# Rewrite of how the attention stage's natural-layout score tile issues its TensorE instructions

A Trainium2 kernel in raw Bass, reviewed for correctness before it was run.

## The reference

~~~python
import numpy as np
import jax
import jax.numpy as jnp
def _softmax(x, axis=-1):
    return jax.nn.softmax(x, axis=axis)
def _gelu(x):
    return jax.nn.gelu(x, approximate=True)
def _silu(x):
    return jax.nn.silu(x)
def _sigmoid(x):
    return jax.nn.sigmoid(x)
def _layernorm(x, axis=-1, eps=1e-05):
    m = jnp.mean(x, axis=axis, keepdims=True)
    v = jnp.var(x, axis=axis, keepdims=True)
    return (x - m) / jnp.sqrt(v + eps)
def _scatter_add(tgt, idx, src, axis=0):
    return tgt.at[idx].add(src)
def _segment_sum(src, seg, n):
    return jax.ops.segment_sum(src, seg, n)
kernel_name = 'mk_seq_postln_d1_jaxref_r8_3568e0'
def setup_inputs(seed: int=0):
    np.random.seed(seed)
    _w = jnp.asarray
    def _L0_attn_setup():
        import jax, jax.numpy as jnp
        import numpy as np
        D_MODEL = 128
        N_HEADS = 16
        D_K = D_MODEL // N_HEADS
        MAX_POS = 64
        ATT_SPAN = MAX_POS
        B, T = (4, 128)
        SCALE_FACTOR = 3
        def _heads(y):
            b, t, _ = y.shape
            return y.reshape(b, t, N_HEADS, D_K).transpose(0, 2, 1, 3)
        key = jax.random.key(seed)
        ks = jax.random.split(key, 16)
        init = lambda k, shape: jax.random.normal(k, shape, dtype=jnp.float32) * 0.02
        inp = {'x': jax.random.normal(ks[0], (B, T, D_MODEL), dtype=jnp.float32), 'Wq': init(ks[1], (D_MODEL, D_MODEL)), 'bq': jnp.zeros((D_MODEL,), jnp.float32), 'Wk': init(ks[2], (D_MODEL, D_MODEL)), 'bk': jnp.zeros((D_MODEL,), jnp.float32), 'Wv': init(ks[3], (D_MODEL, D_MODEL)), 'bv': jnp.zeros((D_MODEL,), jnp.float32), 'Wo': init(ks[4], (D_MODEL, D_MODEL)), 'bo': jnp.zeros((D_MODEL,), jnp.float32), 'Wpk': init(ks[5], (D_MODEL, D_MODEL)), 'bpk': jnp.zeros((D_MODEL,), jnp.float32), 'Wpq': init(ks[6], (D_MODEL, D_MODEL)), 'bpq': jnp.zeros((D_MODEL,), jnp.float32), 'rel_emb': init(ks[7], (2 * ATT_SPAN, D_MODEL))}
        return inp
    _L0_attn_in = _L0_attn_setup()
    def _L0_ffn_setup():
        import jax, jax.numpy as jnp
        import numpy as np
        DIM = 128
        HID = 256
        OUT = 128
        NE = 8
        TOPK = 2
        def _xavier(key, shape):
            fan_in, fan_out = (shape[-2], shape[-1])
            lim = jnp.sqrt(6.0 / (fan_in + fan_out))
            return jax.random.uniform(key, shape, jnp.float32, -lim, lim)
        key = jax.random.key(seed)
        ks = jax.random.split(key, 8)
        X = jax.random.normal(ks[0], (4, 128, DIM), jnp.float32)
        W1 = _xavier(ks[1], (NE, DIM, HID))
        W3 = _xavier(ks[2], (NE, DIM, HID))
        W2 = _xavier(ks[3], (NE, HID, OUT))
        b1 = jnp.zeros((NE, HID), jnp.float32)
        b3 = jnp.zeros((NE, HID), jnp.float32)
        b2 = jnp.zeros((NE, OUT), jnp.float32)
        Wg = _xavier(ks[4], (DIM, NE))
        bg = jnp.zeros((NE,), jnp.float32)
        Wf = _xavier(ks[5], (OUT, OUT))
        bf = jnp.zeros((OUT,), jnp.float32)
        return {'X': X, 'W1': W1, 'b1': b1, 'W3': W3, 'b3': b3, 'W2': W2, 'b2': b2, 'Wg': Wg, 'bg': bg, 'Wf': Wf, 'bf': bf}
    _L0_ffn_in = _L0_ffn_setup()
    _d = {'L0_attn_x': _L0_attn_in['x'], 'L0_attn_Wq': _L0_attn_in['Wq'], 'L0_attn_bq': _L0_attn_in['bq'], 'L0_attn_Wk': _L0_attn_in['Wk'], 'L0_attn_bk': _L0_attn_in['bk'], 'L0_attn_Wv': _L0_attn_in['Wv'], 'L0_attn_bv': _L0_attn_in['bv'], 'L0_attn_Wo': _L0_attn_in['Wo'], 'L0_attn_bo': _L0_attn_in['bo'], 'L0_attn_Wpk': _L0_attn_in['Wpk'], 'L0_attn_bpk': _L0_attn_in['bpk'], 'L0_attn_Wpq': _L0_attn_in['Wpq'], 'L0_attn_bpq': _L0_attn_in['bpq'], 'L0_attn_rel_emb': _L0_attn_in['rel_emb'], 'L0_ffn_W1': _L0_ffn_in['W1'], 'L0_ffn_b1': _L0_ffn_in['b1'], 'L0_ffn_W3': _L0_ffn_in['W3'], 'L0_ffn_b3': _L0_ffn_in['b3'], 'L0_ffn_W2': _L0_ffn_in['W2'], 'L0_ffn_b2': _L0_ffn_in['b2'], 'L0_ffn_Wg': _L0_ffn_in['Wg'], 'L0_ffn_bg': _L0_ffn_in['bg'], 'L0_ffn_Wf': _L0_ffn_in['Wf'], 'L0_ffn_bf': _L0_ffn_in['bf']}
    _x0 = _d['L0_attn_x']
    _d['L0_attn_x'] = jax.random.normal(jax.random.fold_in(jax.random.key(seed), 1), (2, 1024, 128), dtype=_x0.dtype)
    del _x0
    return _d
def reference(L0_attn_x, L0_attn_Wq, L0_attn_bq, L0_attn_Wk, L0_attn_bk, L0_attn_Wv, L0_attn_bv, L0_attn_Wo, L0_attn_bo, L0_attn_Wpk, L0_attn_bpk, L0_attn_Wpq, L0_attn_bpq, L0_attn_rel_emb, L0_ffn_W1, L0_ffn_b1, L0_ffn_W3, L0_ffn_b3, L0_ffn_W2, L0_ffn_b2, L0_ffn_Wg, L0_ffn_bg, L0_ffn_Wf, L0_ffn_bf):
    def _L0_attn_ref(x, Wq, bq, Wk, bk, Wv, bv, Wo, bo, Wpk, bpk, Wpq, bpq, rel_emb):
        import jax, jax.numpy as jnp
        import numpy as np
        D_MODEL = 128
        N_HEADS = 16
        D_K = D_MODEL // N_HEADS
        MAX_POS = 64
        ATT_SPAN = MAX_POS
        B, T = (4, 128)
        SCALE_FACTOR = 3
        def _heads(y):
            b, t, _ = y.shape
            return y.reshape(b, t, N_HEADS, D_K).transpose(0, 2, 1, 3)
        b, t, c = x.shape
        scale = 1.0 / jnp.sqrt(jnp.asarray(D_K * SCALE_FACTOR, x.dtype))
        Q = _heads(x @ Wq.T + bq)
        K = _heads(x @ Wk.T + bk)
        V = _heads(x @ Wv.T + bv)
        rel = jnp.arange(t)[None, :] - jnp.arange(t)[:, None]
        rel_pos = jnp.clip(rel + ATT_SPAN, 0, 2 * ATT_SPAN - 1)
        p2c_pos = jnp.clip(-rel + ATT_SPAN, 0, 2 * ATT_SPAN - 1)
        scores = jnp.einsum('bhqd,bhkd->bhqk', Q, K) * scale
        pos_key = (rel_emb @ Wpk.T + bpk).reshape(2 * ATT_SPAN, N_HEADS, D_K)
        c2p = jnp.einsum('bhqd,shd->bhqs', Q, pos_key) * scale
        c2p = jnp.take_along_axis(c2p, rel_pos[None, None, :, :], axis=-1)
        pos_query = (rel_emb @ Wpq.T + bpq).reshape(2 * ATT_SPAN, N_HEADS, D_K)
        p2c = jnp.einsum('bhkd,shd->bhks', K, pos_query) * scale
        p2c = jnp.take_along_axis(p2c, p2c_pos[None, None, :, :], axis=-1)
        p2c = jnp.swapaxes(p2c, -1, -2)
        scores = scores + c2p + p2c
        probs = jax.nn.softmax(scores, axis=-1)
        ctx = jnp.einsum('bhqk,bhkd->bhqd', probs, V)
        ctx = ctx.transpose(0, 2, 1, 3).reshape(b, t, c)
        return ctx @ Wo.T + bo
    def _L0_ffn_ref(X, W1, b1, W3, b3, W2, b2, Wg, bg, Wf, bf):
        import jax, jax.numpy as jnp
        import numpy as np
        DIM = 128
        HID = 256
        OUT = 128
        NE = 8
        TOPK = 2
        def _xavier(key, shape):
            fan_in, fan_out = (shape[-2], shape[-1])
            lim = jnp.sqrt(6.0 / (fan_in + fan_out))
            return jax.random.uniform(key, shape, jnp.float32, -lim, lim)
        gating = jax.nn.softmax(X @ Wg + bg, axis=-1)
        top_k_indices = jnp.argsort(gating, axis=-1)[..., -TOPK:]
        h1 = jnp.einsum('bsd,edh->bseh', X, W1) + b1
        h3 = jnp.einsum('bsd,edh->bseh', X, W3) + b3
        h = jax.nn.silu(h1 * h3)
        expert_outputs = jnp.einsum('bseh,eho->bseo', h, W2) + b2
        topk_out = jnp.take_along_axis(expert_outputs, top_k_indices[..., None], axis=2)
        topk_w = jnp.take_along_axis(gating, top_k_indices, axis=-1)
        mixed = jnp.sum(topk_w[..., None] * topk_out, axis=2)
        return mixed @ Wf + bf
    x = L0_attn_x
    x = _layernorm(x + _L0_attn_ref(x, L0_attn_Wq, L0_attn_bq, L0_attn_Wk, L0_attn_bk, L0_attn_Wv, L0_attn_bv, L0_attn_Wo, L0_attn_bo, L0_attn_Wpk, L0_attn_bpk, L0_attn_Wpq, L0_attn_bpq, L0_attn_rel_emb), axis=-1)
    x = _layernorm(x + _L0_ffn_ref(x, L0_ffn_W1, L0_ffn_b1, L0_ffn_W3, L0_ffn_b3, L0_ffn_W2, L0_ffn_b2, L0_ffn_Wg, L0_ffn_bg, L0_ffn_Wf, L0_ffn_bf), axis=-1)
    return x
_drawn_inputs = setup_inputs
def setup_inputs(seed=0):
    import zlib
    import numpy as np
    out = dict(_drawn_inputs(seed))
    spreads = {'L0_attn_bq': (0.0, 0.8),
     'L0_attn_bk': (0.0, 0.8),
     'L0_attn_bv': (0.0, 0.1),
     'L0_attn_bo': (0.0, 0.1),
     'L0_attn_bpk': (0.0, 0.8),
     'L0_attn_bpq': (0.0, 0.8),
     'L0_ffn_b1': (0.0, 0.273),
     'L0_ffn_b3': (0.0, 0.277),
     'L0_ffn_b2': (0.0, 0.1),
     'L0_ffn_bg': (0.0, 0.1),
     'L0_ffn_bf': (0.0, 0.1)}
    factors = {'L0_attn_Wq': 8.0,
     'L0_attn_Wk': 8.0,
     'L0_attn_Wv': 8.0,
     'L0_attn_Wpk': 8.0,
     'L0_attn_Wpq': 8.0,
     'L0_attn_rel_emb': 8.0}
    for name, (base, spread) in spreads.items():
        noise = np.random.default_rng([zlib.crc32(name.encode()), seed]).standard_normal(out[name].shape)
        drawn = base * np.exp(spread * noise) if base else spread * noise
        out[name] = jnp.asarray(drawn.astype(out[name].dtype))
    for name, factor in factors.items():
        out[name] = (out[name] * factor).astype(out[name].dtype)
    return out
~~~

## The kernel before

This version passed the check below.

Parts that the change does not touch are left out, as marked.

~~~python
import concourse.bass as bass
from concourse import mybir
from contextlib import ExitStack
F32 = mybir.dt.float32
BF16 = mybir.dt.bfloat16
F32R = mybir.dt.float32r
ALU = mybir.AluOpType
ACT = mybir.ActivationFunctionType
AX_X = mybir.AxisListType.X
B, T, D = 2, 1024, 128
H, DK = 16, 8
P = 128
NT = T // P
UNITS = B * H
S = 128
HALF = S // 2
ROWS = 48
NEAR = 3 * P
QH = 512
SCALE = 1.0 / 24.0 ** 0.5
LOW = -3.0e38
NE, HID = 8, 256
EPS = 1e-5
B_L, A_L, B_R, A_R, BASE_ROWS, M_ROW, T_ROWS = 48, 51, 54, 57, 60, 64, 66
Q_ORDER, K_ORDER = (0, 0, 0, 1, 1, 2), (0, 1, 2, 0, 1, 0)
SLOTS_BEFORE, SLOTS_AFTER = 2, 2
WARM_UP = 80
# ... lines 28 to 46 left out
def prologue(nc, a, scr, keep):
    ctx = ExitStack()
    with ctx:
        def sb(name, shape, dt=F32):
            return ctx.enter_context(nc.sbuf_tensor(name, shape, dt))
        def sem(name):
            return ctx.enter_context(nc.semaphore(name))
# ... lines 54 to 76 left out
        ps = [ctx.enter_context(nc.psum_tensor(f"pp{i}", [P, QH], F32)) for i in range(8)]
# ... lines 78 to 89 left out
        CHUNKS = [(0, 0), (1, 0), (0, 1), (2, 0), (1, 1)]
# ... lines 91 to 96 left out
        def _(sp):
# ... lines 98 to 133 left out
            for dst in (keep["kst"][B_R:B_R + 6, :, 0, :], keep["kst"][B_L:B_L + 6, :, 1, :],
                        keep["qst"][BASE_ROWS:M_ROW, :, :]):
                rows = dst.shape[0]
                sp.dma_start(dst, zrow[0:rows, :].unsqueeze(1).to_broadcast([rows, 4, T])).then_inc(keep["rows_in"], 16)
            sp.wait_ge(stored, 16 * (1 + 6))
        @block.gpsimd
        def _(pool):
# ... lines 141 to 145 left out
            nc.gpsimd.affine_select(out=turn[:], in_=turn[:], compare_op=ALU.not_equal, fill=1.0,
                                    base=0, pattern=[[1, S]], channel_multiplier=1).then_inc(turned, 1)
            nc.gpsimd.memset(keep["ident"][:], 0.0).then_inc(masks, 1)
            pool.wait_ge(masks, 1)
            nc.gpsimd.affine_select(out=keep["ident"][:], in_=keep["ident"][:], compare_op=ALU.not_equal, fill=1.0,
                                    base=0, pattern=[[-1, P]], channel_multiplier=1).then_inc(ident_ready, 1)
            nc.gpsimd.memset(zeros[:], 0.0).then_inc(zero_ready, 1)
# ... lines 153 to 176 left out
            pool.wait_ge(tab_in, 16 * 6)
        @block.tensor
        def _(pe):
            pe.wait_ge(ident_ready, 1)
# ... lines 181 to 185 left out
            for g in range(4):
                pe.wait_ge(x_in, 64)
                o = bank()
                for i in range(4):
                    last = nc.tensor.transpose(o[:, i * P:(i + 1) * P], x_sb[:, 4 * g + i, :], keep["ident"][:])
                last.then_inc(pe_bank, 1)
                step += 1
            pe.wait_ge(w_in, 7 * 16)
            pe.wait_ge(turned, 3)
            for g in range(2):
                o = bank()
                for i in range(4):
                    src = rel_sb[:] if g == 1 and i >= 2 else w_sb[:, 4 * g + i, :]
                    perm = turn[:] if g == 1 and i == 3 else keep["ident"][:]
                    last = nc.tensor.transpose(o[:, i * P:(i + 1) * P], src, perm)
                last.then_inc(pe_bank, 1)
                step += 1
            def project(bb):
                nonlocal step
                for which in range(2):
                    for g in (2 * bb, 2 * bb + 1):
                        o = bank()
                        nc.tensor.matmul(o[:], wT[:, which, :], xT[:, g * QH:(g + 1) * QH], start=True, stop=True)\
                            .then_inc(pe_bank, 1)
                        step += 1
            pe.wait_ge(copied, QK0)
            project(0)
            o = bank()
            nc.tensor.matmul(o[:, 0:S], wT[:, 3, :], relT[:, 0, :], start=True, stop=True)
            nc.tensor.matmul(o[:, S:2 * S], wT[:, 4, :], relT[:, 1, :], start=True, stop=True).then_inc(pe_bank, 1)
            step += 1
            project(1)
            pe.wait_ge(ends_set, 1)
            pe.wait_ge(copied, FAR_AT)
            for g in range(2):
                o = bank()
                for bb in range(B):
                    for which in range(2):
                        r0 = 4 * H * bb + 2 * H * which
                        last = nc.tensor.matmul(o[r0:r0 + 2 * H, :], ends[:, which, :],
                                                qk[:, which, bb * T + g * QH:bb * T + (g + 1) * QH],
                                                start=True, stop=True)
                last.then_inc(pe_bank, 1)
                step += 1
            for g in range(4):
                o = bank()
                for i in range(4):
                    last = nc.tensor.matmul(o[:, i * P:(i + 1) * P], xT[:, (4 * g + i) * P:(4 * g + i + 1) * P],
                                            wT[:, 2, :], start=True, stop=True)
                last.then_inc(pe_bank, 1)
                step += 1
# ... lines 237 to 242 left out
        def _(act):
            copies = [0]
            def evacuate(step):
                act.wait_ge(pe_bank, step + 1)
                o = ps[step % 8]
                if step < 4:
                    nc.scalar.activation(xT[:, step * QH:(step + 1) * QH], o[:], ACT.Copy).then_inc(copied, 1)
                elif step == 4:
                    nc.scalar.activation(wT[:, 0:4, :].rearrange("p a b -> p (a b)"), o[:], ACT.Copy).then_inc(copied, 1)
# ... lines 252 to 259 left out
                elif step < FAR_AT:
                    bb, i = (0, step - QK0) if step < POS else (1, step - QK1)
                    which, g = i // 2, 2 * bb + i % 2
                    nc.scalar.activation(qk[:, which, g * QH:(g + 1) * QH], o[:], ACT.Identity,
                                         bias=bias[:, which:which + 1]).then_inc(copied, 1)
                else:
                    g = step - FAR_AT
                    nc.scalar.activation(far[:, g * QH:(g + 1) * QH], o[:], ACT.Copy).then_inc(copied, 1)
                copies[0] += 1
            def first(c):
# ... lines 270 to 299 left out
        def _(v):
# ... lines 301 to 342 left out
            for g in range(4):
                v.wait_ge(pe_bank, V_AT + g + 1)
                nc.vector.tensor_tensor(keep["v"][:, 4 * g:4 * g + 4, :],
                                        ps[(V_AT + g) % 8][:].rearrange("p (t d) -> p t d", d=D),
                                        bv_row[:].unsqueeze(1).to_broadcast([P, 4, D]), ALU.add).then_inc(v_done, 1)
def attention(nc, a, scr, keep):
    ctx = ExitStack()
    with ctx:
        def sb(name, shape, dt=F32):
            return ctx.enter_context(nc.sbuf_tensor(name, shape, dt))
        def sem(name):
            return ctx.enter_context(nc.semaphore(name))
        ident, identb = keep["ident"], keep["identb"]
        tab = keep["tab"]
        qst, kst = ([keep[n][:, i] for i in range(4)] for n in ("qst", "kst"))
# ... lines 358 to 367 left out
        mrow = sb("mrow", [2 * NT, P], BF16)
        pvs = [sb(f"pvs{i}", [P, QH]) for i in range(2)]
        m_hat = sb("m_hat", [P, NT])
        csum = sb("csum", [P, NT, DK + 1])
        crec = sb("crec", [P, NT])
        nat = [ctx.enter_context(nc.psum_tensor(f"nat{i}", [P, T], F32)) for i in range(2)]
        tps = [ctx.enter_context(nc.psum_tensor(f"tps{i}", [P, QH], F32)) for i in range(2)]
        pv = ctx.enter_context(nc.psum_tensor("pv", [P, QH], F32))
        misc = ctx.enter_context(nc.psum_tensor("misc", [P, QH], F32))
# ... lines 377 to 392 left out
        LOADS = 3 + 3 + 2 + 2
        RAW_LOADS = 6
# ... lines 395 to 399 left out
        FAR = [sum(len(far_pieces(t)) for t in range(n)) for n in range(NT + 1)]
# ... lines 401 to 409 left out
        PV_AT = {5: (1, 0), 7: (1, 1), 1: (2, 2), 3: (2, 3)}
        FIN_AT = 4
        MT_AT = 1
        RAW_AT = {2: 0, 3: 1, 5: 2, 6: 3}
        EARLY = SLOTS_BEFORE
        SUB_AT = {0: (0, 1), 1: (2, 3), 2: (4, 5), 3: (6, 7)}
# ... lines 416 to 439 left out
                    for kind, dst in enumerate((qst[i][A_L:A_L + 3], qst[i][A_R:A_R + 3], kst[i][B_L:B_L + 3, 0],
                                                kst[i][B_R:B_R + 3, 1])):
                        row = ((u // H) * 4 + kind) * H + u % H
                        sp.dma_start(dst, bass.AP(scr["far"], row * 3 * T, [[T, 3], [1, T]])).then_inc(done, 16)
                u = s + 1
                if unit(u):
                    i = u % 2
                    ring = i * 2 * NT * P * 2 * S
                    if u >= 2:
                        sp.wait_ge(skew_in[i], 32 * (u // 2))
                    for kind in range(2):
                        if u == 0:
                            sp.wait_ge(rel_early, kind + 1)
                        else:
                            sp.wait_ge(rel_done, rel_count(u, kind))
                        dst = bass.AP(scr["ring"], ring + kind * NT * P * 2 * S, [[2 * S, P], [P * 2 * S, NT], [1, S]])
                        sp.dma_start(dst, raw[i][:, kind, :, :]).then_inc(skew_out[kind], 16)
                    if u >= 2:
                        sp.wait_ge(near_done, NT * (u - 1))
                        sp.wait_ge(nat_done, NT * (u - 1))
                    for kind in range(2):
                        sp.wait_ge(skew_out[kind], 16 * (u + 1))
                        src = bass.AP(scr["ring"], ring + kind * NT * P * 2 * S,
                                      [[2 * S - 1, P], [P * 2 * S, NT], [1, 2 * S]])
                        sp.dma_start(skew[i][:, kind, :, HALF:HALF + 2 * S], src).then_inc(skew_in[i], 16)
        @block.gpsimd
        def _(pool):
            for i in range(2):
                for c in (0, NEAR - HALF):
                    nc.gpsimd.memset(skew[i][:, :, :, c:c + HALF].rearrange("p a t c -> p (a t) c"), 0.0)\
                        .then_inc(zeroed, 1)
            for i in range(2):
                nc.gpsimd.memset(vst[i][:], 0.0).then_inc(v_zero, 1)
            pool.wait_ge(v_zero, 2)
            for i in range(2):
                nc.gpsimd.memset(vst[i][:, :, DK:DK + 1], 1.0).then_inc(v_ones, 1)
            def set_v(u):
                if u >= 2:
                    pool.wait_ge(pv_done, 4 * (u - 1))
                else:
                    pool.wait_ge(v_ones, 2)
                b, h = u // H, u % H
                nc.gpsimd.tensor_copy(vst[u % 2][:, :, 0:DK], keep["v"][:, b * NT:(b + 1) * NT, h * DK:(h + 1) * DK])\
                    .then_inc(v_set, 1)
            for s in slots():
                u = s + 2
                if not unit(u):
                    if unit(s):
                        set_v(s)
                    if s == UNITS:
                        nc.gpsimd.tensor_tensor(keep["xb"][:], keep["xb"][:],
                                                keep["bo_row"][:].unsqueeze(1).to_broadcast([P, B * NT, D]),
                                                ALU.add).then_inc(xb_done, 1)
                    continue
                r = raw[u % 2]
                for kind in range(2):
                    if kind == 1 and unit(s):
                        set_v(s)
                    if u == 0:
                        continue
                    pool.wait_ge(raw_copied, 4 * u + 2 * kind + 2)
                    if rel_count(u, kind) >= 2:
                        pool.wait_ge(rel_done, rel_count(u, kind) - 1)
                    mask, col = ((keep["cmask"], S - 1), (keep["pmask"], 0))[kind]
                    for t in range(NT):
                        last = nc.gpsimd.tensor_scalar(fix[:, t, :], mask[:], r[:, kind, t, col:col + 1], 0.0,
                                                       ALU.mult, ALU.add)
                    last.then_inc(fix_done, 1)
                    pool.wait_ge(fix_done, rel_count(u, kind))
                    nc.gpsimd.tensor_tensor(r[:, kind], r[:, kind], fix[:], ALU.subtract).then_inc(rel_done, 1)
        @block.tensor
        def _(pe):
            def natural(u, t):
                n = NT * u + t
                if n == 0:
                    pe.wait_ge(zeroed, 4)
                    pe.wait_ge(keep["rows_in"], 16 * 3)
                if t == 0:
                    pe.wait_ge(unit_in[u % 4], 16 * LOADS * (u // 4 + 1))
                    if u == 0:
                        for _ in range(WARM_UP):
                            nc.tensor.matmul(nat[0][:, 0:2 * S], identb[:], keep["cmask"][:].bitcast(BF16),
                                             start=True, stop=True)
                    pe.wait_ge(skew_in[u % 2], 32 * (u // 2 + 1))
                if n >= 2:
                    pe.wait_ge(near_done, n - 1)
                    pe.wait_ge(far_done, FAR[NT] * ((n - 2) // NT) + FAR[(n - 2) % NT + 1])
                o, q, k = nat[t % 2], qst[u % 4], kst[u % 4]
                pk = skew[u % 2][:, 1]
                edge = min(t * P + HALF, T)
                jobs = []
                for side, c0, c1 in ((0, 0, edge), (1, edge, T)):
                    for b0 in (0, QH):
                        l, r = max(c0, b0), min(c1, b0 + QH)
                        if r > l:
                            jobs.append((b0, l, lambda st_, l=l, r=r, side=side: nc.tensor.matmul(
                                o[:, l:r], q[0:BASE_ROWS, t * P:(t + 1) * P], k[0:BASE_ROWS, side, l:r],
                                start=st_, stop=False, skip_group_check=True)))
                for kt, p1, x0 in ((t - 1, P, 2 * P), (t, P, P), (t + 1, HALF, 0)):
                    if 0 <= kt < NT:
                        c = kt * P
                        jobs.append((c // QH * QH, c, lambda st_, kt=kt, p1=p1, x0=x0, c=c: nc.tensor.matmul(
                            o[:, c:c + p1], pk[0:p1, kt, x0:x0 + P], ident[0:p1, 0:p1],
                            start=False, stop=True, is_transpose=True, skip_group_check=True)))
                seen = set()
                for b0, _, job in jobs:
                    last = job(b0 not in seen)
                    seen.add(b0)
                last.then_inc(nat_done, 1)
            def transposed(u, n):
                kt, half = n // 2, n % 2
                g = 16 * u + n
                if g >= 2:
                    pe.wait_ge(exp_done, g - 1)
                elif g == 0:
                    pe.wait_ge(raw_copied, 4 * EARLY)
                pe.wait_ge(sub_done, NT * u + min(NT, kt + 2))
                o, q, k = tps[n % 2], qst[u % 4], kst[u % 4]
                G = near[u % 2]
                h0, h1 = half * QH, (half + 1) * QH
                first, last = True, None
                n0, n1 = max(h0, (kt - 1) * P), min(h1, kt * P + P + HALF)
                for side, c0, c1 in ((1, h0, min(h1, (kt - 1) * P)), (0, max(h0, kt * P + P + HALF), h1)):
                    if c1 > c0:
                        last = nc.tensor.matmul(o[:, c0 - h0:c1 - h0], k[0:T_ROWS, side, kt * P:(kt + 1) * P],
                                                q[0:T_ROWS, c0:c1], start=first, stop=False, skip_group_check=True)
                        first = False
                if n1 > n0:
                    for qt, p1, x0 in ((kt - 1, P, 2 * P), (kt, P, P), (kt + 1, HALF, 0)):
                        c = qt * P
                        if h0 <= c < h1 and 0 <= qt < NT:
                            last = nc.tensor.matmul(o[:, c - h0:c - h0 + p1], G[0:p1, qt, x0:x0 + P],
                                                    ident[0:p1, 0:p1], start=first, stop=True,
                                                    is_transpose=True, skip_group_check=True)
                            first = False
                last.then_inc(t_done, 1)
            for s in slots():
                for t in range(NT):
                    if unit(s):
                        natural(s, t)
                    if t == MT_AT and unit(s - 1):
                        u = s - 1
                        pe.wait_ge(m_done, u + 1)
                        if unit(s + 1):
                            pe.wait_ge(raw_copied, 4 * (s + 2))
                        elif unit(s - 3):
                            pe.wait_ge(fin_done, s - 2)
                        nc.tensor.transpose(misc_b[0:2 * NT, 0:P], mparts[:].rearrange("p a t -> p (a t)"), identb[:])\
                            .then_inc(mT_done, 1)
                    u, tiles = t_tiles(s, t)
                    if tiles and tiles[0] == 0:
                        pe.wait_ge(m_rows, 16 * (u + 1))
                    for n in tiles:
                        transposed(u, n)
                    if t in PV_AT:
                        lag, g = PV_AT[t]
                        u = s - lag
                        if unit(u):
                            pe.wait_ge(exp_done, 16 * u + 4 * g + 4)
                            if g == 0:
                                pe.wait_ge(v_set, u + 1)
                            if g == 0 and u >= 1:
                                pe.wait_ge(pv_copied, u)
                            for j in range(4):
                                last = nc.tensor.matmul(pv[32 * j:32 * j + 32, :], vst[u % 2][:, 2 * g + j // 2, :],
                                                        probs[:, 4 * g + j, :], start=g == 0, stop=g == 3)
                            last.then_inc(pv_done, 1)
                    if t == FIN_AT and unit(s - 2):
                        u = s - 2
                        pe.wait_ge(pv_copied, u + 1)
                        if unit(s + 2):
                            pe.wait_ge(raw_copied, 4 * (s + 2) + 2)
                        elif unit(s - 1):
                            pe.wait_ge(m_copied, s)
                        else:
                            pe.wait_ge(fin_done, u)
                        for i in range(4):
                            last = nc.tensor.transpose(misc[:, i * P:(i + 1) * P], pvs[u % 2][:, i * P:(i + 1) * P], ident[:])
                        last.then_inc(finT_done, 1)
                    if t in RAW_AT and unit(s + 2):
                        u, r = s + 2, RAW_AT[t]
                        kind, half = r // 2, r % 2
                        if r == 0:
                            pe.wait_ge(raw_in[u % 2], 16 * RAW_LOADS * (u // 2 + 1))
                        bank = (misc, tps[0], tps[1], pv)[r] if u < EARLY else misc
                        if u < EARLY:
                            if u >= 1:
                                pe.wait_ge(raw_copied, 4 * (u - 1) + r + 1)
                        elif r == 0 and unit(s - 1):
                            pe.wait_ge(m_copied, s)
                        elif r == 2 and unit(s - 2):
                            pe.wait_ge(fin_done, s - 1)
                        else:
                            pe.wait_ge(raw_copied, 4 * u + r)
                        for i in range(4):
                            tt = 4 * half + i
                            lhs = (rawq, rawk)[kind][u % 2][:, tt * P:(tt + 1) * P]
                            last = nc.tensor.matmul(bank[:, i * P:(i + 1) * P], lhs, tab[:, kind, u % H, :],
                                                    start=True, stop=True)
                        last.then_inc(raw_done, 1)
        @block.scalar
# ... lines 641 to 680 left out
        def _(v):
# ... lines 682 to 699 left out
            def finish(u):
                v.wait_ge(finT_done, u + 1)
                nc.vector.tensor_reduce(csum[:].rearrange("p (h t) n -> p h t n", h=2),
                                        misc[:].rearrange("p (t r h n) -> p h t n r", t=4, r=2, h=2)[:, :, :, 0:DK + 1, :],
                                        AX_X, ALU.add).then_inc(fin_step, 1)
                v.wait_ge(fin_step, 2 * u + 1)
                nc.vector.reciprocal(crec[:], csum[:, :, DK]).then_inc(fin_step, 1)
# ... lines 707 to 711 left out
            for s in slots():
                for t in range(NT):
                    if unit(s):
# ... lines 715 to 722 left out
                        lo, hi = near_cols(t)
                        x0 = lo - (t - 1) * P
                        x1 = x0 + hi - lo
                        nc.vector.tensor_tensor_reduce(out=near[u % 2][:, t, x0:x1], in0=nat[t % 2][:, lo:hi],
                                                       in1=skew[u % 2][:, 0, t, x0:x1], scale=1.0, scalar=LOW,
                                                       op0=ALU.add, op1=ALU.max,
                                                       accum_out=st[:, t, 0:1]).then_inc(near_done, 1)
                        for piece, c0, c1 in far_pieces(t):
# ... lines 731 to 734 left out
                    if t in SUB_AT and unit(s - 1):
# ... lines 736 to 738 left out
                        for i in SUB_AT[t]:
                            lo, hi = near_cols(i)
                            g = near[u % 2][:, i, lo - (i - 1) * P:hi - (i - 1) * P]
                            nc.vector.tensor_scalar(g, g, m_hat[:, i:i + 1], None, ALU.add).then_inc(sub_done, 1)
                if unit(s):
                    v.wait_ge(near_done, NT * (s + 1))
# ... lines 745 to 752 left out
                    v.wait_ge(m_done, s + 1)
                    nc.vector.tensor_tensor(m_hat[:], mparts[:, 0, :], mparts[:, 1, :], ALU.add).then_inc(m_hat_done, 1)
def ffn(nc, a, keep, out):
    ctx = ExitStack()
    NTOK = B * NT
    GROUPS = NTOK // 4
    GATE = 5
    FIRST_DOWN = GATE + 8
    HS = FIRST_DOWN + 2
    with ctx:
        def sb(name, shape, dt=F32):
            return ctx.enter_context(nc.sbuf_tensor(name, shape, dt))
        def sem(name):
            return ctx.enter_context(nc.semaphore(name))
        ident = keep["ident"]
        w1 = sb("w1", [P, NE, HID])
        w3 = sb("w3", [P, NE, HID])
# ... lines 770 to 796 left out
        acc = keep["v"]
        h3b = [sb(f"h3b{i}", [P, QH]) for i in range(2)]
        hg = [sb(f"hg{i}", [P, QH]) for i in range(2)]
        hs = [keep["probs"][:, i] for i in range(HS)]
        epsc = sb("epsc", [P, 1])
        warm = sb("warm", [P, 1])
        ps = [ctx.enter_context(nc.psum_tensor(f"pf{i}", [P, QH], F32)) for i in range(8)]
        UP = 5
        DOWN, SIDE = (5, 6), 7
# ... lines 806 to 817 left out
        PER_GROUP = 2 * NE
        LAST = len(units) - 1
        entries = []
        for g in range(GROUPS):
            for e in (0, 1, 2, 3, 4, NE, 5, 6, 7):
                n = PER_GROUP * g + (12 if e == NE else 2 * e + 3)
                entries.append((g, e, max(n, FIRST_DOWN + len(entries))))
        ENTRY = {(g, e): k for k, (g, e, _) in enumerate(entries)}
        NEXT_X1 = {0: 1, 2: 2, 3: 3}
        MIXT_AT, FINAL_AT, OUT_AT = PER_GROUP + 7, PER_GROUP + 9, PER_GROUP + 10
        ROOTS_AT = LAST - 4
# ... lines 829 to 854 left out
        def _(pool):
# ... lines 856 to 876 left out
            for i in range(NTOK):
                nc.gpsimd.tensor_scalar(b2diag[:, i, :], b2rep[:], tile_mask[:, i:i + 1], 0.0, ALU.mult, ALU.add)\
                    .then_inc(bd, 1)
            pool.wait_ge(wf_in, 32)
            pool.wait_ge(x1_done, 4 * GROUPS)
            pool.wait_ge(x1T, GROUPS)
            nc.gpsimd.tensor_tensor(x1[:], x1[:], bf[:].unsqueeze(1).to_broadcast([P, NTOK, D]), ALU.add)\
                .then_inc(x1_bf, 1)
            for g in range(GROUPS - 1):
                pool.wait_ge(rr2, g + 1)
                for i in range(4 * g, 4 * g + 4):
                    nc.gpsimd.tensor_scalar(y[:, i, :], y[:, i, :], mv[:, i, 0:1], rstd[:, i:i + 1],
                                            ALU.subtract, ALU.mult).then_inc(od_first, 1)
        @block.tensor
        def _(pe):
            def transposes(g, src, bank, done):
                for i in range(4):
                    last = nc.tensor.transpose(ps[bank][:, i * P:(i + 1) * P], src[:, 4 * g + i, :], ident[:])
                last.then_inc(done, 1)
            def project(g):
                pe.wait_ge(ctxT_c, g + 1)
                for i in range(4):
                    last = nc.tensor.matmul(ps[4 + g][:, i * P:(i + 1) * P], xT[:, 4 * g + i, :], keep["woT"][:],
                                            start=True, stop=True)
                last.then_inc(proj, 1)
            def down_entry(k):
# ... lines 903 to 906 left out
                if e == NE:
                    last = nc.tensor.matmul(o[:], gwT[:], b2diag[:, 4 * g:4 * g + 4, :], start=True, stop=True)
                else:
                    m = PER_GROUP * g + 2 * e
                    pe.wait_ge(hsd, m + 2)
                    for i in range(4):
                        for c in range(2):
                            last = nc.tensor.matmul(o[:, i * P:(i + 1) * P], hs[(m + c) % HS][:, i * P:(i + 1) * P],
                                                    w2[:, e, c, :], start=c == 0, stop=c == 1)
                last.then_inc(down, 1)
# ... lines 917 to 919 left out
            def final(g, bank):
                pe.wait_ge(mixT_c, g + 1)
                for i in range(4):
                    last = nc.tensor.matmul(ps[bank][:, i * P:(i + 1) * P], xT[:, 4 * g + i, :], wf[:],
                                            start=True, stop=True)
                last.then_inc(fin, 1)
            transposes(0, keep["ctx"], 0, ctxT)
# ... lines 927 to 937 left out
            for n, (g, e, c) in enumerate(units):
# ... lines 939 to 945 left out
                for j, w_h, w_l in ((2 * n, w3_hi, w3_lo), (2 * n + 1, w1_hi, w1_lo)):
# ... lines 947 to 951 left out
                    o, cols = ps[j % UP], slice(c * P, (c + 1) * P)
                    nc.tensor.matmul(o[:], w_h[:, e, cols], x_h, start=True, stop=False)
                    nc.tensor.matmul(o[:], w_l[:, e, cols], x_h, start=False, stop=False)
                    if n == 0:
                        pe.wait_ge(x_lo_first, 1)
                    nc.tensor.matmul(o[:], w_h[:, e, cols], x_l, start=False, stop=True).then_inc(up, 1)
                if n in NEXT_X1:
                    m = NEXT_X1[n]
# ... lines 960 to 965 left out
                if n == GATE - 1:
                    pe.wait_ge(w_gate, 32)
                    pe.wait_ge(x1T_c, GROUPS)
                    for i in range(NTOK):
                        last = nc.tensor.matmul(ps[SIDE][:, i * NE:(i + 1) * NE], xT[:, i, :], wg[:], start=True, stop=True)
                    last.then_inc(lg, 1)
                    pe.wait_ge(w2_in, 16)
                if n == FIRST_DOWN:
                    pe.wait_ge(gwd, 1)
                    nc.tensor.transpose(ps[SIDE][:, 0:P], gw[:].rearrange("p t e -> p (t e)"), ident[:]).then_inc(gwTd, 1)
                if n == entries[ENTRY[0, NE]][2]:
                    pe.wait_ge(gwTc, 1)
# ... lines 978 to 1064 left out
        def _(v):
# ... lines 1066 to 1080 left out
            def residual(g):
                v.wait_ge(proj, g + 1)
                nc.vector.tensor_tensor(y[:, 4 * g:4 * g + 4, :].rearrange("p t d -> p (t d)"), ps[4 + g][:],
                                        keep["xb"][:, 4 * g:4 * g + 4, :].rearrange("p t d -> p (t d)"),
                                        ALU.add).then_inc(yadd, 1)
                v.wait_ge(yadd, g + 1)
                norm_stats(g, rs)
            def mix(k):
# ... lines 1089 to 1093 left out
                if e == NE:
                    whole = acc[:, 4 * g:4 * g + 4, :].rearrange("p t d -> p (t d)")
                    nc.vector.tensor_tensor(whole, o[:], whole, ALU.add).then_inc(mixed, 4)
                    return
                for i in range(4):
# ... lines 1099 to 1102 left out
                    else:
                        nc.vector.scalar_tensor_tensor(out=acc[:, tt, :], in0=o[:, i * P:(i + 1) * P],
                                                       scalar=gw[:, tt, e:e + 1], in1=acc[:, tt, :],
                                                       op0=ALU.mult, op1=ALU.add).then_inc(mixed, 1)
            def output_stats(g, bank):
                v.wait_ge(fin, g + 1)
                if g == 0:
                    v.wait_ge(x1_bf, 1)
                nc.vector.tensor_tensor(y[:, 4 * g:4 * g + 4, :].rearrange("p t d -> p (t d)"), ps[bank][:],
                                        x1[:, 4 * g:4 * g + 4, :].rearrange("p t d -> p (t d)"), ALU.add).then_inc(fy, 1)
                v.wait_ge(fy, g + 1)
                norm_stats(g, rs2)
# ... lines 1115 to 1130 left out
            one_over(3, rt, rr)
            fl = lambda x: x[:].rearrange("p t e f -> p t (e f)")
            k = 0
            for n, (g, e, c) in enumerate(units):
# ... lines 1135 to 1138 left out
                nc.vector.scalar_tensor_tensor(out=hg[n % 2][:], in0=ps[(2 * n + 1) % UP][:], scalar=b1[:, e, c:c + 1],
                                               in1=h3b[n % 2][:], op0=ALU.add, op1=ALU.mult).then_inc(hgd, 1)
                if n in (0, 1):
                    first_norm(2 + n)
                if n == GATE:
                    v.wait_ge(lg, 1)
                    nc.vector.tensor_tensor(logit[:], ps[SIDE][:, 0:NTOK * NE].rearrange("p (t e) -> p t e", e=NE),
                                            bg[:].unsqueeze(1).to_broadcast([P, NTOK, NE]), ALU.add).then_inc(lgc, 1)
                    v.wait_ge(lgc, 1)
                    step(nc.vector.tensor_reduce(gmax[:], logit[:], AX_X, ALU.max))
                    nc.vector.tensor_tensor(logit[:], logit[:], gmax[:].unsqueeze(2).to_broadcast([P, NTOK, NE]),
                                            ALU.subtract).then_inc(glog, 1)
                if n == GATE + 1:
                    v.wait_ge(gexp, 1)
                    step(nc.vector.tensor_reduce(gmax[:], gate[:], AX_X, ALU.add))
                    step(nc.vector.reciprocal(gmax[:], gmax[:]))
                    step(nc.vector.tensor_tensor(gate[:], gate[:], gmax[:].unsqueeze(2).to_broadcast([P, NTOK, NE]),
# ... lines 1156 to 1164 left out
                if n == GATE + 3:
                    step(nc.vector.tensor_tensor(fl(beats), fl(beats), fl(ties), ALU.add))
                if n == GATE + 4:
                    step(nc.vector.tensor_reduce(rank[:], beats[:], AX_X, ALU.add))
                    step(nc.vector.tensor_scalar(rank[:], rank[:], 1.5, None, ALU.is_lt))
                    nc.vector.tensor_tensor(gw[:], gate[:], rank[:], ALU.mult).then_inc(gwd, 1)
# ... lines 1171 to 1187 left out
NAMES = ["L0_attn_x", "L0_attn_Wq", "L0_attn_bq", "L0_attn_Wk", "L0_attn_bk", "L0_attn_Wv", "L0_attn_bv",
# ... lines 1189 to 1191 left out
def build(nc, a, out):
    scr = {
        "qparts": nc.dram_tensor("qparts", [UNITS, 3, DK, T], BF16, kind="Internal"),
        "kparts": nc.dram_tensor("kparts", [UNITS, 3, DK, T], BF16, kind="Internal"),
        "far": nc.dram_tensor("far_rows", [P, 3, T], BF16, kind="Internal"),
        "tab": nc.dram_tensor("pos_parts", [3, P, 2 * S], BF16, kind="Internal"),
        "ring": nc.dram_tensor("skew_ring", [2, 2, NT * P, 2 * S], F32, kind="Internal"),
    }
    ctx = ExitStack()
    with ctx:
        keep = {}
        for name, shape, dt in (("ident", [P, P], F32), ("identb", [P, P], BF16), ("cmask", [P, S], F32),
# ... lines 1204 to 1207 left out
            keep[name] = ctx.enter_context(nc.sbuf_tensor(name, shape, dt))
        keep["probs"] = ctx.enter_context(nc.sbuf_tensor("probs", [P, 16, QH], F32))
        stacks = ExitStack()
        with stacks:
            keep["tab"] = stacks.enter_context(nc.sbuf_tensor("tab", [ROWS, 2, H, S], BF16))
            keep["qst"] = stacks.enter_context(nc.sbuf_tensor("qst", [T_ROWS, 4, T], BF16))
            keep["kst"] = stacks.enter_context(nc.sbuf_tensor("kst", [T_ROWS, 4, 2, T], BF16))
            for name in ("rawq", "rawk"):
                keep[name] = [stacks.enter_context(nc.sbuf_tensor(f"{name}{i}", [ROWS, T], BF16)) for i in range(2)]
            keep["parts_stored"] = [stacks.enter_context(nc.semaphore(f"parts_stored{b}")) for b in range(B)]
            keep["far_stored"] = stacks.enter_context(nc.semaphore("far_stored"))
            keep["rows_in"] = stacks.enter_context(nc.semaphore("rows_in"))
            keep["raw_in"] = [stacks.enter_context(nc.semaphore(f"raw_in{i}")) for i in range(2)]
# ... lines 1221 to 1223 left out
def kernel(**inputs):
    import numpy as np
    import concourse.bacc as bacc
    from concourse.bass_utils import run_bass_kernel_spmd
    nc = bacc.Bacc("TRN2", target_bir_lowering=False, num_devices=1)
    arrays, args = {}, {}
    for name in NAMES:
        x = np.ascontiguousarray(inputs[name])
        arrays[f"in_{name}"] = x
        args[name] = nc.dram_tensor(f"in_{name}", x.shape, mybir.dt.from_np(x.dtype), kind="ExternalInput").ap()
    out = nc.dram_tensor("out_0_dram", (B, T, D), F32, kind="ExternalOutput").ap()
# ... lines 1235 to 1237 left out
~~~

## The change

The `natural` helper fills one 128-row score tile: content and far-position matmuls over all 1024 key columns, then transposes that add the near p2c band. The earlier version collected deferred jobs in a list and replayed them with a start flag per PSUM bank. This version issues each instruction where it is described and keeps a set of the banks already started. The aim is simpler code that produces the same instruction stream.

~~~diff
--- before.py
+++ after.py
@@ -526,26 +526,21 @@
                     pe.wait_ge(far_done, FAR[NT] * ((n - 2) // NT) + FAR[(n - 2) % NT + 1])
                 o, q, k = nat[t % 2], qst[u % 4], kst[u % 4]
                 pk = skew[u % 2][:, 1]
                 edge = min(t * P + HALF, T)
-                jobs = []
+                started = set()
                 for side, c0, c1 in ((0, 0, edge), (1, edge, T)):
                     for b0 in (0, QH):
                         l, r = max(c0, b0), min(c1, b0 + QH)
                         if r > l:
-                            jobs.append((b0, l, lambda st_, l=l, r=r, side=side: nc.tensor.matmul(
-                                o[:, l:r], q[0:BASE_ROWS, t * P:(t + 1) * P], k[0:BASE_ROWS, side, l:r],
-                                start=st_, stop=False, skip_group_check=True)))
+                            nc.tensor.matmul(o[:, l:r], q[0:BASE_ROWS, t * P:(t + 1) * P], k[0:BASE_ROWS, side, l:r],
+                                             start=b0 not in started, stop=False, skip_group_check=True)
+                            started.add(b0)
                 for kt, p1, x0 in ((t - 1, P, 2 * P), (t, P, P), (t + 1, HALF, 0)):
                     if 0 <= kt < NT:
                         c = kt * P
-                        jobs.append((c // QH * QH, c, lambda st_, kt=kt, p1=p1, x0=x0, c=c: nc.tensor.matmul(
-                            o[:, c:c + p1], pk[0:p1, kt, x0:x0 + P], ident[0:p1, 0:p1],
-                            start=False, stop=True, is_transpose=True, skip_group_check=True)))
-                seen = set()
-                for b0, _, job in jobs:
-                    last = job(b0 not in seen)
-                    seen.add(b0)
+                        last = nc.tensor.matmul(o[:, c:c + p1], pk[0:p1, kt, x0:x0 + P], ident[0:p1, 0:p1],
+                                                start=False, stop=True, is_transpose=True, skip_group_check=True)
                 last.then_inc(nat_done, 1)
             def transposed(u, n):
                 kt, half = n // 2, n % 2
                 g = 16 * u + n
~~~

## The check

The check is the build for the chip, then a run in the instruction-level simulator with its race detector on. The run must end, and the outputs must be finite and agree with the reference within bounds. The ways it can end:

A. it passes
B. a data race: two accesses to the same memory (SBUF, PSUM or DRAM) that nothing orders, a PSUM bank conflict among them
C. a semaphore race: a wait that different increments can meet, or an increment or clear that is not ordered with a wait and can change what the wait sees
D. deadlock or hang: instructions wait on each other for ever, whether the build finds the cycle, the simulator stops, or the run times out
E. NaN or inf turns up in an output or on the way
F. wrong values: finite, but they differ from the reference by more than the check allows
G. a read of memory that was never written or still holds another tile's data, or an access out of bounds
H. the build refuses the kernel: no space, an operand or instruction that the hardware rules do not allow, or a check of the builder such as low-precision accumulation
I. the chip stops the program with an error

## The review, before the run

The change is confined to `natural(u, t)` in the attention TensorE block. The question is whether the emitted stream differs from the old one in order, operands, flags or semaphore updates.

**Order.** The old code appended the base matmuls (side 0 then 1, each over `b0` 0 then `QH`), then the transposes for `t-1`, `t`, `t+1`. It replayed the list without sorting. The new loops issue in the same nested order.

**Start flags.** This is the place that deserves the least trust, because a second start in a bank would clear its written-bits and lose partial sums. The old replay passed `b0 not in seen`, and only the matmul lambdas used it. The transposes ignored `st_` and hard-coded `start=False`. The new code uses `start=b0 not in started` and adds `b0` only after a matmul is issued. By tile:
- t=0, edge 64: [0,64) starts bank 0, [64,512) continues it, [512,1024) starts bank 1.
- t=3, edge 448: [0,448) starts, [448,512) continues, [512,1024) starts.
- t=4, edge 576: [0,512) starts, [512,576) starts bank 1, [576,1024) continues.
- t=7, edge 960: [0,512) starts, [512,960) starts, [960,1024) continues.

Each bank gets exactly one start per tile, on its first instruction. The old `seen` set gave the same flags. `started` is recreated on every call, so nothing leaks from tile to tile.

**Coverage before the transposes.** The matmuls cover columns 0 to 1024, so each transposed band lands on columns already written in this tile. `c` is a multiple of 128 and `p1` is at most 128, so no transpose crosses a bank. The accumulating fp32 transposes with `start=False` are the instructions that passed before.

**Late binding.** The old lambdas froze `l`, `r`, `side`, `kt`, `p1`, `x0` and `c` as defaults. The new calls run immediately, so they see the same values. `o`, `q`, `k` and `pk` are set once per call. `l`, `r` and `c` are local to `natural`, so the `r` used in the `RAW_AT` branch of the slot loop is untouched.

**The semaphore.** `last.then_inc(nat_done, 1)` must sit on the final instruction. `last` is now assigned only in the transpose loop. `kt = t` always satisfies `0 <= kt < NT`, so `last` is always bound. The final transpose is `t+1`, or `t` at t=7, as it was in the old replay. The skill's TensorE page says matmuls complete in program order, so one increment on the last covers the tile. The count stays at one per tile and NT=8 per unit, which matches the SP wait `NT * (u - 1)`.

**PSUM reuse.** `nat[t % 2]` is rewritten two tiles later. Before that, `pe.wait_ge(near_done, n - 1)` and the `far_done` wait require the readers of tile n-2 to be finished. These lines precede the edit and are unchanged. The two `nat` tensors take four banks and `tps`, `pv` and `misc` take the other four.

**Inputs.** `skew_in[u % 2]`, `unit_in[u % 4]`, `rows_in` and `zeroed` are still waited on before the first instruction. SP still waits for `nat_done` and `near_done` before overwriting `skew`.

**Shapes and dtypes.** Slices `q[0:BASE_ROWS, ...]`, `k[0:BASE_ROWS, side, l:r]`, `pk[0:p1, kt, x0:x0 + P]` and `ident[0:p1, 0:p1]` match the old ones one for one. No output exceeds 512 columns. `skip_group_check=True` is kept on both forms.

**Numerics.** The accumulation order is the same, so the values are the same. No remaining code in `natural` refers to `jobs` or `seen`.

All suspicions close on identical emission against a version that passed.

Chances: A 97%, B 0.5%, C 0.3%, D 0.4%, E 0.2%, F 0.7%, G 0.3%, H 0.5%, I 0.1%.

Forecast: A.

## The result

The version passed the check.

## Why

The change holds because `natural` emits the same TensorE stream as before: same order, operands, flags and increment. The version before passed the same check, and the diff touches nothing outside `natural`. The sameness is established by reading; no instruction listing of the two versions is printed.

**Start flags.** Each `nat` tile spans two banks, split at `QH` = 512. The flag is now `start=b0 not in started`, and `started.add(b0)` follows the matmul inside `if r > l`. With `edge = min(t * P + HALF, T)`, the edges are 64, 192, 320 and 448 for t = 0 to 3, and 576, 704, 832 and 960 for t = 4 to 7.

- For t = 0 to 3, `[0, edge)` starts bank 0, `[edge, 512)` continues it, and `[512, 1024)` starts bank 1.
- For t = 4 to 7, `[0, 512)` starts bank 0, `[512, edge)` starts bank 1, and `[edge, 1024)` continues it.

The old `seen` set gave these same flags. The transposes had `start=False` hard-coded in their lambdas and ignored `st_`, so they need no entry in the set.

Three small slips here could have broken it (not run):

- A start on every matmul. At t = 0 the start of `[64, 512)` would clear the written-bits of columns 0 to 63. The Trainium skill, "PSUM — Partial Sum Buffer", says such a start clears the bits of the whole 2 KiB bank on the quadrants written, and leaves the data. The transpose onto columns 0 to 127 would then overwrite columns 0 to 63 instead of adding to them. The values would be finite and wrong.
- `started.add(b0)` outside `if r > l`. For t = 0 to 3, side 0 issues nothing in bank 1 but would still mark it. The matmul over `[512, 1024)` would then run without a start, and could add onto an earlier tile's sums.
- `started` created once, outside `natural`. Only the first tile would carry starts, and later tiles would add onto whatever their banks held wherever the written-bits were set.

**The increment.** `last` is now bound only in the transpose loop. `kt = t` always passes `0 <= kt < NT`, so `last` is never unbound. It ends as the transpose for `t + 1`, or for `t` at t = 7, which is the last job of the old list. Matmuls complete in issue order, so one `last.then_inc(nat_done, 1)` covers the tile. The count stays at 8 per unit, which `sp.wait_ge(nat_done, NT * (u - 1))` relies on. An increment left on the last base matmul could have fired before the transposes landed. One on every transpose would have counted 2 or 3 per tile and met that wait early.

**Captured names.** The old lambdas froze `l`, `r`, `side`, `kt`, `p1`, `x0` and `c` as defaults. The new calls run at once and see the same values. Had the list been kept and the defaults dropped, each lambda would have seen the last values of its loops (not run).

**Reuse of `nat`.** The waits `pe.wait_ge(near_done, n - 1)` and the `far_done` wait stand before the edit. They still require the readers of tile n - 2 to be done before `nat[t % 2]` is rewritten.

**What is not settled.** VectorE's own wait before reading `nat`, and the declaration of `skew`, are in lines left out. For those, the evidence is that this version and the one before it both pass. Nothing shown says whether build time or run time changed.

## On a chip

The simulator pass does not show that a chip adds the `is_transpose` matmuls with `start=False` onto the base scores. The Trainium skill, "PSUM — Partial Sum Buffer", says transposes of 1- or 2-byte elements never accumulate. Of fp32 transposes it reports that one set the written-bit, but it does not state that they add on trn2, and no chip run is shown.

## The review in hindsight

The forecast of A was right. The step that decided it was reducing the question to "whether the emitted stream differs from the old one in order, operands, flags or semaphore updates" and then checking each of the four.

The start flags, named as the least trusted place, were worked out with real column ranges. Tiles t = 0, 3, 4 and 7 include those on both sides of the point where `edge` crosses 512. The unworked tiles, t = 1, 2, 5 and 6, fall into the same two patterns.

The second deciding step was noticing that `last` is now bound only in the transpose loop, and closing it with "`kt = t` always satisfies `0 <= kt < NT`". No real flaw shows in the argument.

## What to carry to other kernels

When deferred jobs are turned into immediate calls, compare the two instruction streams: order, operands, start flags, and which instruction carries the semaphore increment. Work the start flags out per PSUM bank at the trips where a range is empty or crosses a bank edge, because a second start in a bank clears the written-bits of columns already written there, on the quadrants it writes. Check also that the variable holding the last instruction is bound on every path and still names the final one issued.
